# A change to a kernel

A Trainium2 kernel in raw Bass. Each change is traced through the code before it is run; then its result is given, and at the end why.

## The inputs

From the reference program:

~~~python
kernel_name = 'mk_early_fusion_d2_tok_img768_r4_2fbfd4'
~~~

The reference program's inputs, by name, type and shape:

~~~text
x: float32 [16, 3, 96, 96]
txt: float32 [16, 77, 192]
L0_tok_conv_w: float32 [192, 3, 16, 16]
L0_tok_conv_b: float32 [192]
L0_tok_pos_table: float32 [1024, 192]
L0_attn_memory: float32 [8, 192]
L0_attn_Wq: float32 [192, 192]
L0_attn_bq: float32 [192]
L0_attn_Wk: float32 [192, 192]
L0_attn_bk: float32 [192]
L0_attn_Wv: float32 [192, 192]
L0_attn_bv: float32 [192]
L0_attn_Wo: float32 [192, 192]
L0_attn_bo: float32 [192]
L0_ffn_scale: float32 [192]
L0_ffn_gate_w: float32 [16, 192]
L0_ffn_gate_b: float32 [16]
L0_ffn_w1: float32 [16, 192, 384]
L0_ffn_b1: float32 [16, 384]
L0_ffn_w2: float32 [16, 192, 192]
L0_ffn_b2: float32 [16, 192]
L1_attn_w_qkv: float32 [576, 192]
L1_attn_w_g0: float32 [288, 96]
L1_attn_w_g1: float32 [288, 96]
L1_attn_w_proj: float32 [192, 192]
L1_attn_b_proj: float32 [192]
L1_ffn_wq: float32 [192, 192]
L1_ffn_bq: float32 [192]
L1_ffn_wk: float32 [192, 192]
L1_ffn_bk: float32 [192]
L1_ffn_wv: float32 [192, 192]
L1_ffn_bv: float32 [192]
L1_ffn_wo: float32 [192, 192]
L1_ffn_bo: float32 [192]
L1_ffn_ln1_g: float32 [192]
L1_ffn_ln1_b: float32 [192]
L1_ffn_ln2_g: float32 [192]
L1_ffn_ln2_b: float32 [192]
L1_ffn_fc1_w: float32 [768, 192]
L1_ffn_fc1_b: float32 [768]
L1_ffn_fc2_w: float32 [192, 768]
L1_ffn_fc2_b: float32 [192]
L1_ffn_r_ln_g: float32 [192]
L1_ffn_r_ln_b: float32 [192]
L1_ffn_r_in_w: float32 [128, 192]
L1_ffn_r_in_b: float32 [128]
L1_ffn_r_o1_w: float32 [128, 256]
L1_ffn_r_o1_b: float32 [128]
L1_ffn_r_o2_w: float32 [64, 128]
L1_ffn_r_o2_b: float32 [64]
L1_ffn_r_o3_w: float32 [4, 64]
L1_ffn_r_o3_b: float32 [4]
L1_ffn_lra_down: float32 [3, 64, 192]
L1_ffn_lra_up: float32 [3, 192, 64]
~~~

## The kernel

This version passes the check below. Parts that the changes do not touch are left out, as marked.

~~~python
from contextlib import ExitStack
import numpy as np
import concourse.bass as bass
from concourse import mybir
ALU = mybir.AluOpType
ACT = mybir.ActivationFunctionType
AX = mybir.AxisListType
F32 = mybir.dt.float32
F32R = mybir.dt.float32r
U32 = mybir.dt.uint32
I32 = mybir.dt.int32
B = 16
# ... lines 13 to 24 left out
E, TOPK, I = 16, 4, 192
# ... lines 26 to 30 left out
        self.sem, self.per = sem, per
# ... lines 32 to 45 left out
def done(s, it, n):
    return s.sem, s.per * (it + 1) + n + 1
def before(n, ring, per):
    return n - ring if n >= ring else max(m for m in range(per) if m % ring == n % ring) - per
def credit(eng, *sems):
    for s in sems:
        eng.sem_inc(s.sem, s.per)
def settle(eng, S):
    eng.sem_inc(S.settled, 1)
# ... lines 55 to 80 left out
class X:
    rows = 128
    halves = 2
    steps = STEPS // halves
    tokens = B // halves * N
    cap = tokens + rows
    blocks = (tokens * TOPK + E * (rows - 1)) // rows
    wide = 3 * I
    spare = blocks - -(-tokens * TOPK // rows)
    dump = E * cap
# ... lines 91 to 101 stand in the diff
    nx, t0, at = X.blocks, TABLE * h, slice(X.blocks * h, X.blocks * (h + 1))
    if part == 0:
        nv.tensor_tensor(S.tat[:, h, :], T.full[0:1, h, :], S.bands[0:1, h, :], ALU.add).then_inc(S.tails_ok, 1)
        nv.tensor_tensor(T.over, bc(T.full[:, h, :].unsqueeze(2), [N, E, E]), bc(S.steps[0:N, :].unsqueeze(1), [N, E, E]), ALU.is_gt
                         ).then_inc(S.table, 1)
        dve.wait_ge(S.table, t0 + 2)
        nv.tensor_reduce(T.nb[:], T.over, AX.X, ALU.add).then_inc(S.table, 1)
        dve.wait_ge(S.table, t0 + 3)
        nv.tensor_tensor(T.below, S.upto[0:N, :, :], bc(T.nb[:].unsqueeze(1), [N, E, E]), ALU.mult).then_inc(S.table, 1)
        dve.wait_ge(S.table, t0 + 4)
        nv.tensor_reduce(T.cum[:], T.below, AX.X, ALU.add).then_inc(S.table, 1)
    if part == 1:
        dve.wait_ge(S.table, t0 + 5)
        nv.tensor_tensor(T.le[:], bc(T.cum[0:1, :].unsqueeze(1), [1, nx, E]), bc(S.iota[0:1, 0:nx].unsqueeze(2), [1, nx, E]), ALU.is_le
                         ).then_inc(S.table, 1)
        dve.wait_ge(S.table, t0 + 6)
        nv.tensor_reduce(T.eb[:], T.le[:], AX.X, ALU.add).then_inc(S.table, 1)
        dve.wait_ge(S.table, t0 + 7)
        nv.tensor_tensor(T.le[:], T.le[:], bc(T.cum[0:1, :].unsqueeze(1), [1, nx, E]), ALU.mult).then_inc(S.table, 1)
    if part == 2:
        dve.wait_ge(S.table, t0 + 8)
        nv.tensor_reduce(T.start[:], T.le[:], AX.X, ALU.max).then_inc(S.table, 1)
        nv.tensor_scalar(T.ew[:], T.eb[:], float(E - 1), float(X.wide), ALU.min, ALU.mult).then_inc(S.table, 1)
        nv.tensor_tensor(T.first[:], T.cum[:], T.nb[:], ALU.subtract).then_inc(S.table, 1)
        dve.wait_ge(S.table, t0 + 11)
        nv.scalar_tensor_tensor(out=S.shift[:, h, :], in0=T.first[:], scalar=float(X.rows), in1=S.bands[0:N, h, :], op0=ALU.mult,
                                op1=ALU.subtract).then_inc(S.shift_ok, 1)
        nv.tensor_tensor(T.inner[:], S.iota[0:1, 0:nx], T.start[:], ALU.subtract).then_inc(S.table, 1)
        nv.tensor_copy(S.wat[:, at], T.ew[:]).then_inc(S.table_ok, 1)
        dve.wait_ge(S.table, t0 + 12)
        nv.tensor_scalar(T.inner[:], T.inner[:], float(X.rows), None, ALU.mult).then_inc(S.table, 1)
        dve.wait_ge(S.table, t0 + 13)
        nv.scalar_tensor_tensor(out=T.row[:], in0=T.eb[:], scalar=float(X.cap), in1=T.inner[:], op0=ALU.mult, op1=ALU.add
                                ).then_inc(S.table, 1)
        dve.wait_ge(S.table, t0 + 14)
        nv.tensor_scalar(S.rat[:, at], T.row[:], float(h * X.half), None, ALU.add).then_inc(S.table_ok, 1)
def scattered(nc, dram, S, it, c0, c1):
    for c in range(c0, c1):
        j, k = it * G + c // TOPK, c % TOPK
        nc.gpsimd.indirect_dma_start(
            out=dram.xs, out_offset=bass.IndirectOffsetOnAxis(ap=S.pos[:, j, k:k + 1], axis=0),
            in_=S.t[:, j, :], in_offset=None).then_inc(S.sent[it], 16)
def collected(nc, pool, dram, S, it, c0, c1):
    if it >= 2:
        pool.wait_ge(S.mixed, G * TOPK * (it - 1))
    for c in range(c0, c1):
        j, k = c // TOPK, c % TOPK
        nc.gpsimd.indirect_dma_start(
            out=S.yk[:, it % 2, j, k, :], out_offset=None, in_=dram.ys[it // X.steps],
            in_offset=bass.IndirectOffsetOnAxis(ap=S.place[:, it * G + j, k:k + 1], axis=0)).then_inc(S.got[it], 16)
# ... lines 152 to 179 left out
def attn0_phase(nc, dram, S):
    with ExitStack() as ctx:
        def sb(name, shape, dt=F32):
            return ctx.enter_context(nc.sbuf_tensor("a0_" + name, shape, dt))
        def sem(name, per):
            return counted(nc, ctx, "a0_" + name, per)
# ... lines 186 to 190 left out
        S.w1h, S.w1l = sb("w1h", [LO, 3 * D], F32R), sb("w1l", [LO, 3 * D], F32R)
        S.w2hh, S.w2l = sb("w2hh", [2 * HI, 3 * D], F32R), sb("w2l", [HI, 3 * D], F32R)
# ... lines 193 to 202 left out
        e4, s4, r4, w4 = sb("e4", [N, G, TOPK]), sb("s4", [N, G]), sb("r4", [N, G]), sb("w4", [N, G, TOPK])
# ... lines 204 to 208 left out
        SC, PT, O1, O2, H0, H1 = range(6)
        att = Tiles(nc, ctx, "a0_att", bank[3:6], ["dve", "act", "act", "dve", "dve", "dve"])
        T1, T2, LG, RK = range(4)
        rout = Tiles(nc, ctx, "a0_rout", bank[6:8], ["act", "dve", "dve", "dve"])
        mean1_ok, mean2_ok = sem("mean1_ok", 2 * G), sem("mean2_ok", 2 * G)
        rstd1_ok, root2_ok = sem("rstd1_ok", 2), sem("root2_ok", 6)
# ... lines 215 to 222 stand in the diff
        patches = S.wa[:, 0:n_patches].rearrange("p (s k n) -> p s k n", s=STEPS, k=KT)
        conv = S.wa[:, n_patches:n_patches + n_conv].rearrange("p (k n) -> p k n", k=KT)
        pos = S.wa[0:ODD + NP, n_patches + n_conv:n_patches + n_conv + D]
        convb = S.wa[0:ODD + NP, n_patches + n_conv + D:n_patches + n_conv + 2 * D]
        one = lambda name: ctx.enter_context(nc.semaphore("a0_" + name))
        patches_in, txt_in = [one(f"patches_in{i}") for i in range(STEPS)], [one(f"txt_in{i}") for i in range(STEPS)]
        pos_in, pos_ok, tok_ps, tok_ok, ident0, later_in = (one(n) for n in ("pos_in", "pos_ok", "tok_ps", "tok_ok", "ident0", "later_in"))
        block = ctx.enter_context(nc.Block())
        def rows(it):
            return S.H[0:N, :, :].rearrange("p b d -> p (b d)")[:, bass.ds(it * (G * D), G * D)].rearrange(
# ... lines 233 to 237 left out
        def steps(eng, lead, body, tail):
# ... lines 239 to 241 left out
            tail(STEPS - 1)
        @block.tensor
        def _(pe):
# ... lines 245 to 267 left out
            def qk(it):
                pe.wait_ge(*proj.copied(it, X1))
                pe.wait_ge(*proj.copied(it, X2))
                for n, col in ((Q1, w.q), (K1, w.k)):
                    for half, (c0, c1) in enumerate(((0, LO), (LO, D))):
                        pe.wait_ge(*proj.free(it, n + half))
                        o = images(proj.bank(n + half)[0:c1 - c0, 0:G * NK])
# ... lines 275 to 301 left out
            def p_transposed(it):
                pe.wait_ge(*done(p_ok, it, 0))
                pe.wait_ge(*att.free(it, PT))
                for j in range(G):
                    m = nc.tensor.transpose(att.bank(PT)[0:NK, j * N:(j + 1) * N], p[:, j, :], S.ident[0:N, 0:N])
                m.then_inc(att.filled.sem, 1)
# ... lines 308 to 326 left out
            def logits(it):
                pe.wait_ge(*rout.copied(it, T1))
                pe.wait_ge(*rout.copied(it, T2))
                pe.wait_ge(*rout.free(it, LG))
                for j in range(G):
                    o = rout.bank(LG)[0:N, j * E:(j + 1) * E]
                    mm(o, tS1[:, j, :], S.w0a[:, w.g:w.g + E], start=True, stop=False)
                    m = mm(o, tS2[0:HI + 1, j, :], S.w0b[:, w.g:w.g + E], start=False, stop=True)
                m.then_inc(rout.filled.sem, 1)
            def ranks(it):
                pe.wait_ge(*done(picked, it, MASK))
                pe.wait_ge(*done(picked, it, CARRY + G - 1))
                pe.wait_ge(*rout.free(it, RK))
                o = rout.bank(RK)[0:N, 0:G * E]
                mm(o, S.ahead[0:N, 0:N], mask[:].rearrange("p g e -> p (g e)"), start=True, stop=False)
                mm(o, S.ones[0:N, 0:N], carry[:].rearrange("p g e -> p (g e)"), start=False, stop=True
                   ).then_inc(rout.filled.sem, 1)
# ... lines 344 to 359 left out
            def t_transposed(it):
                if it == X.steps:
                    pe.wait_ge(S.table, 1)
                pe.wait_ge(*rout.free(it, T2))
                pe.wait_ge(*rout.free(it, T1))
                for m, c0, c1 in ((T1, 0, LO), (T2, LO, D)):
                    for j in range(G):
                        if m == T1:
                            pe.wait_ge(*done((t_ok, ta_ok)[j // 2], it, j % 2))
                        i = nc.tensor.transpose(rout.bank(m)[0:c1 - c0, j * N:(j + 1) * N], t[:, it * G + j, c0:c1], S.ident[0:N, 0:N])
                    i.then_inc(rout.filled.sem, 1)
# ... lines 371 to 387 stand in the diff
                    counts(it // X.steps - 1)
            def tail(it):
                t_transposed(it)
                logits(it)
                ranks(it)
                counts(X.halves - 1)
            steps(pe, lead, body, tail)
        @block.scalar
        def _(act):
            credit(act, *(ts.outs["act"] for ts in (proj, att, rout)), exp_ok, xh_ok, ta_ok, hx_ok, e4x_ok)
# ... lines 398 to 413 left out
            def x_high(it):
                act.wait_ge(*done(proj.filled, it, X1))
                cp(c1h[:, :, 0:N], images(proj.bank(X1)[0:LO, 0:GN]), ACT.Copy).then_inc(xh_ok.sem, 1)
                act.wait_ge(*done(proj.filled, it, X2))
                cp(c2s[0:HI, :, 0:N], images(proj.bank(X2)[0:HI, 0:GN]), ACT.Copy).then_inc(xh_ok.sem, 1)
            def rows_out(it):
                act.wait_ge(*done(root2_ok, it, 5))
                for j in (2, 3):
                    cp(t[:, it * G + j, :], S.H[0:N, it * G + j, :], ACT.Identity, scale=rs2[:, 1, j:j + 1], bias=nm[:, 1, j:j + 1]
                       ).then_inc(ta_ok.sem, 1)
# ... lines 424 to 436 left out
            def v_copy(it):
                act.wait_ge(*done(proj.filled, it, V1))
                act.wait_ge(*done(att.filled, it, O2 - att.filled.per))
                cp(v[:, 2:4, :], proj.bank(V1)[0:NK, 0:2 * D].rearrange("p (g n) -> p g n", g=2), ACT.Copy
                   ).then_inc(proj.out(V1), 1)
            def exp(it):
                act.wait_ge(*att.copied(it, SC))
                cp(p[:], p[:], ACT.Exp, scale=float(D) ** -0.5).then_inc(exp_ok.sem, 1)
            def p_copy(it):
                act.wait_ge(*done(att.filled, it, PT))
                cp(pT[:], images(att.bank(PT)[0:NK, 0:GN]), ACT.Copy).then_inc(att.out(PT), 1)
# ... lines 448 to 450 left out
            def t_copy(it):
                act.wait_ge(*done(rout.filled, it, T1))
                act.wait_ge(*done(rout.filled, it, LG - rout.filled.per))
                cp(tS1[:], images(rout.bank(T1)[0:LO, 0:GN]), ACT.Identity, scale=S.c0a[:, w.cs:w.cs + 1]
                   ).then_inc(rout.out(T1), 1)
            def top_exp(it):
                act.wait_ge(*done(picked, it, E4))
                cp(e4[:], e4[:], ACT.Exp).then_inc(e4x_ok.sem, 1)
            def shifted():
                act.wait_ge(S.experts_in, 16 * 9)
                lin = S.wb[HI:HI + 1, :].rearrange("p (e f) -> p e f", e=E)[:, :, I:2 * I]
                cp(lin, lin, ACT.Copy, bias=1.0).then_inc(S.shifted, 1)
            def lead():
                loads()
                whole()
# ... lines 466 to 482 stand in the diff
                    keep(it - 1)
                o_copy(it)
                if not first:
                    top_exp(it - 1)
                if it == 2:
                    shifted()
            def tail(it):
                rows_out(it)
                t_copy(it)
# ... lines 492 to 494 left out
            steps(act, lead, body, tail)
        @block.gpsimd
        def _(pool):
            credit(pool, rstd1_ok, root2_ok)
            ts, tt = nc.gpsimd.tensor_scalar, nc.gpsimd.tensor_tensor
            def constants():
# ... lines 501 to 508 left out
                for h in range(X.halves):
                    ts(S.bands[:, h, :], S.iota[:, 0:E], float(X.cap), float(h * X.half), ALU.mult, ALU.add).then_inc(S.consts_ok, 1)
                ts(S.steps[:], S.iota[:, 0:E], float(X.rows), None, ALU.mult).then_inc(S.consts_ok, 1)
# ... lines 512 to 530 left out
            def root2(it):
                pool.wait_ge(*done(mean2_ok, it, 2 * G - 1))
                pool.wait_ge(*done(hx_ok, it, -1))
                ts(ve2[:, 0, :], mv2[:, :, 1], 1.0, EPS, ALU.mult, ALU.add).then_inc(root2_ok.sem, 1)
                ts(ve2[:, 1, :], mv2[:, :, 1], 1.0 + EPS, EPS * EPS, ALU.mult, ALU.add).then_inc(root2_ok.sem, 1)
                pool.wait_ge(*done(root2_ok, it, 1))
                tt(rs2[:], ve2[:], S.mhalf[0:N, :].rearrange("p (r g) -> p r g", r=2), ALU.pow).then_inc(root2_ok.sem, 1)
                pool.wait_ge(*done(root2_ok, it, 2))
                tt(mc[:], bc(mv2[:, :, 0].unsqueeze(1), [N, 2, G]), rs2[:], ALU.mult).then_inc(root2_ok.sem, 1)
                ts(up1[:], rs2[:, 0, :], 1.0, None, ALU.add).then_inc(root2_ok.sem, 1)
                pool.wait_ge(*done(root2_ok, it, 3))
                ts(nm[:], mc[:], -1.0, None, ALU.mult).then_inc(root2_ok.sem, 1)
            def scatter(it, c0, c1):
                pool.wait_ge(*done(picked, it, POS))
                scattered(nc, dram, S, it, c0, c1)
# ... lines 546 to 567 stand in the diff
                for j in range(G):
                    nv.bn_stats(st[:, j, :], src[:, j, :]).then_inc(m_ok.sem, 1)
                dve.wait_ge(*done(m_ok, it, G - 1))
                for j in range(G):
                    nv.bn_aggr(m[:, j, :], st[:, j, :]).then_inc(m_ok.sem, 1)
            def norm(it, m, m_ok, r, r_ok, out, ok):
                src = rows(it)
# ... lines 575 to 590 left out
            def mean1(it):
                dve.wait_ge(tok_ok, 2 * (it + 1))
                dve.wait_ge(txt_in[it], 16)
                mean(it, stats, mv, mean1_ok)
            def norm1(it):
                dve.wait_ge(*done(proj.filled, it, X2 - proj.filled.per))
                norm(it, mv, mean1_ok, rstd, rstd1_ok, xn, xn_ok)
# ... lines 598 to 621 left out
            def v_copy(it):
                dve.wait_ge(*done(att.filled, it, O2 - att.filled.per))
                dve.wait_ge(*done(proj.filled, it, V0))
                nv.tensor_copy(v[:, 0:2, :], proj.bank(V0)[0:NK, 0:2 * D].rearrange("p (g n) -> p g n", g=2)
                               ).then_inc(proj.out(V0), 1)
            def softmax_in(it):
                sc = images(att.bank(SC)[0:N, 0:G * NK])
                dve.wait_ge(*done(att.filled, it, SC))
                nv.tensor_reduce(mx[:], sc, AX.X, ALU.max).then_inc(mx_ok.sem, 1)
                dve.wait_ge(*done(mx_ok, it, 0))
                dve.wait_ge(*done(att.filled, it, PT - att.filled.per))
                nv.tensor_tensor(p[:], sc, bc(mx[:].unsqueeze(2), [N, G, NK]), ALU.subtract).then_inc(att.out(SC), 1)
            def softmax_out(it):
                dve.wait_ge(*done(exp_ok, it, 0))
                nv.tensor_reduce(rs[:], p[:], AX.X, ALU.add).then_inc(sum_ok.sem, 1)
                dve.wait_ge(*done(sum_ok, it, 0))
                nv.reciprocal(ri[:], rs[:]).then_inc(rec_ok.sem, 1)
                dve.wait_ge(*done(rec_ok, it, 0))
                nv.tensor_tensor(p[:], p[:], bc(ri[:].unsqueeze(2), [N, G, NK]), ALU.mult).then_inc(p_ok.sem, 1)
# ... lines 641 to 644 left out
            def residual(it):
                hg = rows(it)
# ... lines 647 to 654 left out
            def rows_out(it):
                dve.wait_ge(*done(mean2_ok, it, 2 * G - 1))
                dve.wait_ge(*done(root2_ok, it, 2))
                for j in (0, 1):
                    nv.tensor_scalar(t[:, it * G + j, :], S.H[0:N, it * G + j, :], mv2[:, j, 0:1], rs2[:, 1, j:j + 1],
                                     ALU.subtract, ALU.mult).then_inc(t_ok.sem, 1)
            def t_copy(it):
                dve.wait_ge(*done(rout.filled, it, T2))
                dve.wait_ge(*done(rout.filled, it, LG - rout.filled.per))
                nv.tensor_scalar(tS2[0:HI, :, :], images(rout.bank(T2)[0:HI, 0:GN]), S.c0b[:, w.cs:w.cs + 1], None, ALU.mult
                                 ).then_inc(rout.out(T2), 1)
            def top4(it):
                dve.wait_ge(*done(rout.filled, it, LG))
                nv.tensor_copy(g[:], images(rout.bank(LG)[0:N, 0:G * E])).then_inc(rout.out(LG), 1)
                dve.wait_ge(*rout.copied(it, LG))
                for j in range(G):
                    nv.max(top[:, j, :], g[:, j, :]).then_inc(picked.sem, 1)
                dve.wait_ge(*done(picked, it, TOP + G - 1))
                nv.tensor_tensor(e4[:], top[:, :, 0:TOPK], bc(top[:, :, 0:1], [N, G, TOPK]), ALU.subtract
                                 ).then_inc(picked.sem, 1)
                for j in range(G):
                    nv.max_index(idx[:, j, :], top[:, j, :], g[:, j, :]).then_inc(picked.sem, 1)
                dve.wait_ge(*done(picked, it, IDX + G - 1))
                nv.tensor_copy(idxf[:], idx[:, :, 0:TOPK]).then_inc(picked.sem, 1)
            def chosen(it):
                dve.wait_ge(*done(picked, it, IDXF))
                nv.tensor_tensor(oh(it), bc(S.iota[0:N, 0:E].unsqueeze(1).unsqueeze(3), [N, G, E, TOPK]),
                                 bc(idxf[:].unsqueeze(2), [N, G, E, TOPK]), ALU.is_equal).then_inc(picked.sem, 1)
                dve.wait_ge(*done(picked, it, OH))
                dve.wait_ge(*done(rout.filled, it, RK - rout.filled.per))
                nv.tensor_reduce(mask[:], oh(it), AX.X, ALU.add).then_inc(picked.sem, 1)
                if it % X.steps:
                    nv.tensor_copy(carry[:, 0, :], count[:]).then_inc(picked.sem, 1)
                else:
                    nv.memset(carry[:, 0, :], 0.0).then_inc(picked.sem, 1)
                dve.wait_ge(*done(picked, it, MASK))
                for j in range(1, G):
                    dve.wait_ge(*done(picked, it, CARRY + j - 1))
                    nv.tensor_tensor(carry[:, j, :], carry[:, j - 1, :], mask[:, j - 1, :], ALU.add).then_inc(picked.sem, 1)
                dve.wait_ge(*done(picked, it, CARRY + G - 1))
                i = nv.tensor_tensor(count[:], carry[:, G - 1, :], mask[:, G - 1, :], ALU.add)
                if it % X.steps == X.steps - 1:
# ... lines 697 to 708 stand in the diff
                                 ).then_inc(rout.out(RK), 1)
                dve.wait_ge(*rout.copied(it, RK))
                nv.tensor_tensor(ohs[:], oh(it), bc(slot[:].unsqueeze(3), [N, G, E, TOPK]), ALU.mult).then_inc(picked.sem, 1)
                dve.wait_ge(*done(picked, it, OHS))
                nv.tensor_reduce(S.posf[:, it * G:(it + 1) * G, :], ohs[:].rearrange("p g e k -> p g k e"), AX.X, ALU.add).then_inc(picked.sem, 1)
                dve.wait_ge(*done(picked, it, POSF))
                nv.tensor_copy(S.pos[:, it * G:(it + 1) * G, :], S.posf[:, it * G:(it + 1) * G, :]).then_inc(picked.sem, 1)
# ... lines 716 to 719 left out
            def lead():
                positioned()
                embedded(0)
                mean1(0)
                embedded(1)
                rest()
                norm1(0)
                embedded(2)
                x_low(0)
                embedded(3)
# ... lines 730 to 758 stand in the diff
                    full(it // X.steps - 1)
                if last:
                    for part in range(3):
                        block_table(nc, dve, S, 0, part)
            def tail(it):
                mean2(it)
                rows_out(it)
                t_copy(it)
                top4(it)
                chosen(it)
                weights(it)
                positions(it)
                full(X.halves - 1)
                dve.wait_ge(*done(picked, STEPS - 1, POS))
            steps(dve, lead, body, tail)
        @block.sync
        def _(sp):
            sp.dma_start(conv, dram.conv).then_inc(patches_in[0], 16)
            for i in range(STEPS):
                sp.dma_start(patches[:, i, :, :], dram.patches[:, i, :, :]).then_inc(patches_in[i], 16)
                sp.dma_start(S.H[NP:N, i * G:(i + 1) * G, :], dram.txt[i * G:(i + 1) * G, :, :].rearrange("b t d -> t b d")
                             ).then_inc(txt_in[i], 16)
            for c in (3, 2, 1, 0):
                e = slice(c * 4 * X.wide, (c + 1) * 4 * X.wide)
                if c == 2:
                    sp.wait_ge(tok_ps, STEPS)
                    sp.wait_ge(tok_ok, 2 * STEPS)
                sp.dma_start(S.wa[:, e], dram.wa[:, e]).then_inc(S.experts_in, 16)
                sp.dma_start(S.wb[0:HI, e], dram.wb[0:HI, e]).then_inc(S.experts_in, 16)
            sp.dma_start(S.wb[HI:HI + 1, :], dram.wb[HI:HI + 1, :]).then_inc(S.experts_in, 16)
            sp.wait_ge(S.consts_ok, S.n_consts)
            for h in range(X.halves):
                for i in range(X.spare):
                    r0 = h * X.half + X.dump + i * X.rows
                    sp.dma_start(dram.xs[r0:r0 + X.rows, :], S.zeros[:]).then_inc(S.zeroed, 16)
            tails(sp, dram, S, 0, 0, E)
def experts_phase(nc, dram, S):
    LIMIT, ALPHA = 7.0, 1.702
    SIG_LIMIT = float(1.0 / (1.0 + np.exp(-ALPHA * LIMIT)))
    R, NB = X.rows, X.halves * X.blocks
# ... lines 799 to 801 left out
    with ExitStack() as ctx:
        def sb(name, shape, dt=F32):
            return ctx.enter_context(nc.sbuf_tensor("ex_" + name, shape, dt))
        def sem(name):
            return ctx.enter_context(nc.semaphore("ex_" + name))
# ... lines 807 to 811 left out
        up = [ctx.enter_context(nc.psum_tensor(f"ex_up{i}", [128, 2, 512], F32)) for i in range(2)]
# ... lines 813 to 822 left out
        def _(sp):
            def load(b):
                row = sp.value_load(S.rat[0:1, b:b + 1], min_val=0, max_val=X.last)
                if b >= RING:
                    sp.wait_ge(xt_ps, (b - RING) // 2 + 1)
                sp.dma_start(xb[:, b % RING, :], dram.xs[bass.ds(row, R), :]).then_inc(x_in[b % RING], 16)
            def store(b):
                sp.wait_ge(y_ok, b // 2 + 1)
                sp.dma_start(dram.ys[b // HB][b % HB * R:(b % HB + 1) * R, :], yb[:, b % RING, :]).then_inc(y_out[b % RING], 16)
            def ready(h):
                sp.wait_ge(S.table_ok, 2 * (h + 1))
                sp.wait_ge(S.zeroed, 16 * (X.halves * X.spare + E * (h + 1)))
                for it in range(X.steps * h, X.steps * (h + 1)):
                    sp.wait_ge(S.sent[it], 16 * G * TOPK)
            ready(0)
# ... lines 838 to 845 stand in the diff
                    load(b + RING)
                if b % 2 and b >= 5:
                    store(b - 5)
                    store(b - 4)
            for b in range(NB - 4, NB):
                store(b)
            for s in range(RING):
                sp.wait_ge(y_out[s], 16 * -(-(NB - s) // RING))
        @block.tensor
        def _(pe):
# ... lines 856 to 869 left out
            def widened(p):
                for h in range(2):
                    b = 2 * p + h
                    at_weight[b] = pe.value_load(S.wat[0:1, b:b + 1], min_val=0, max_val=(E - 1) * X.wide)
# ... lines 874 to 879 left out
                for h in range(2):
                    w, t = at_weight[2 * p + h], slice(h * R, (h + 1) * R)
                    o = up[p % 2][:, h, 0:2 * I]
                    mm(o, x1[:, p % 3, t], S.wa[:, bass.ds(w, 2 * I)], start=True, stop=False)
                    m = mm(o, x2[:, p % 3, t], S.wb[:, bass.ds(w, 2 * I)], start=False, stop=True)
# ... lines 885 to 895 left out
            def narrowed(p):
# ... lines 897 to 900 left out
                for h in range(2):
                    w, t = at_weight.pop(2 * p + h) + 2 * I, slice(h * R, (h + 1) * R)
                    o = yp[:, h * D:(h + 1) * D]
                    mm(o, a1[:, p % 2, t], S.wa[:, bass.ds(w, D)], start=True, stop=False)
                    m = mm(o, a2[:, p % 2, t], S.wb[:, bass.ds(w, D)], start=False, stop=True)
# ... lines 906 to 922 left out
        def _(act):
# ... lines 924 to 942 left out
                cp(yb[:, s:s + 2, :], yp[:, 0:2 * D].rearrange("p (h d) -> p h d", h=2), ACT.Copy).then_inc(y_ok, 1)
            x_copy(0)
            x_copy(1)
            sigmoid(0)
            for p in range(NPAIR):
                if p + 1 < NPAIR:
# ... lines 949 to 954 stand in the diff
        @block.vector
        def _(dve):
            nv = nc.vector
            def gated(p):
                dve.wait_ge(up_ps, p + 1)
                dve.wait_ge(sg_ok, p + 1)
# ... lines 961 to 981 left out
            def places(h):
                dve.wait_ge(S.shift_ok, h + 1)
                js = slice(h * BH, (h + 1) * BH)
                nv.tensor_tensor(ohy, S.oh[:, js, :, :], bc(S.shift[:, h, :].unsqueeze(1).unsqueeze(3), [N, BH, E, TOPK]), ALU.mult
                                 ).then_inc(place, 1)
                dve.wait_ge(place, 3 * h + 1)
                nv.tensor_reduce(moved[:], ohy.rearrange("p g e k -> p g k e"), AX.X, ALU.add).then_inc(place, 1)
                dve.wait_ge(place, 3 * h + 2)
# ... lines 990 to 1002 stand in the diff
                    mixed(nc, dve, S, 0, p - (NPAIR - 7))
        @block.gpsimd
        def _(pool):
            for it in range(X.steps, STEPS):
                scattered(nc, dram, S, it, 0, G * TOPK)
# ... lines 1008 to 1012 left out
def attn1_phase(nc, dram, S):
# ... lines 1014 to 1017 left out
    NU = len(UNITS)
# ... lines 1019 to 1022 left out
    with ExitStack() as ctx:
        def sb(name, shape, dt=F32):
            return ctx.enter_context(nc.sbuf_tensor("a1_" + name, shape, dt))
        def sem(name, per):
            return counted(nc, ctx, "a1_" + name, per)
# ... lines 1028 to 1047 left out
        mx_ok, exp_ok = sem("mx_ok", NU), sem("exp_ok", NU)
        sum_ok, rec_ok, nrm_ok = sem("sum_ok", 2), sem("rec_ok", 2), sem("nrm_ok", 2)
# ... lines 1050 to 1054 left out
        def rows(it):
            return S.H[0:N, :, :].rearrange("p b d -> p (b d)")[:, bass.ds(it * (G * D), G * D)].rearrange(
                "p (b d) -> p b d", b=G)
        def steps(eng, lead, body, tail):
# ... lines 1059 to 1061 left out
            tail(STEPS - 1)
# ... lines 1063 to 1065 left out
        def _(sp):
            for t, src in S.late_loads:
                sp.dma_start(t, src).then_inc(S.late_in, 16)
            sp.wait_ge(S.late_in, 16 * len(S.late_loads))
        @block.tensor
        def _(pe):
# ... lines 1072 to 1245 left out
            def tail(it):
                late_o(it)
                late_h(it)
            steps(pe, lead, body, tail)
        @block.scalar
        def _(act):
# ... lines 1252 to 1260 left out
            def exp(it, n):
                act.wait_ge(*units.copied(it, n))
                pp = p[:, n % SLOTS, :, :]
                cp(pp, pp, ACT.Exp, scale=SCALE).then_inc(exp_ok.sem, 1)
# ... lines 1265 to 1268 left out
            def lead():
# ... lines 1270 to 1273 left out
                for n in range(AHEAD):
                    exp(0, n)
                evac(0, proj, Q1, q[:, 1, :], 128)
                pre_v(0)
            def body(it, first, last):
                for n in range(NU):
                    act.wait_ge(*done(pt_ps, it, n))
                    cp(pT[:, n % 3, :, :], PT[0:N, 0:GN], ACT.Copy).then_inc(pt_out.sem, 1)
                    if n + AHEAD < NU or not last:
                        exp(*unit(it, n + AHEAD))
# ... lines 1284 to 1328 left out
        def _(dve):
            credit(dve, mean_ok, xn_ok, proj.outs["dve"], group.outs["dve"], units.outs["dve"], mx_ok, sum_ok, rec_ok,
# ... lines 1331 to 1335 left out
            def stat(it):
                hg = rows(it)
# ... lines 1338 to 1342 left out
            def norm(it):
                hg = rows(it)
# ... lines 1345 to 1358 left out
            def softmax_in(it, n):
                sc = images(units.bank(n)[0:N, 0:GN])
                dve.wait_ge(*done(units.filled, it, n))
                nv.tensor_reduce(mx[:, n % 2, :], sc, AX.X, ALU.max).then_inc(mx_ok.sem, 1)
                dve.wait_ge(*done(mx_ok, it, n))
# ... lines 1364 to 1366 left out
            def normalise(it, i):
# ... lines 1368 to 1370 left out
                nv.tensor_reduce(rs[:], pp, AX.X, ALU.add).then_inc(sum_ok.sem, 1)
                dve.wait_ge(*done(sum_ok, it, i))
                nv.reciprocal(ri[:], rs[:]).then_inc(rec_ok.sem, 1)
                dve.wait_ge(*done(rec_ok, it, i))
# ... lines 1375 to 1380 left out
            def divide(it, g):
                tile = O[0:N, :].rearrange("p (g h d) -> p g h d", g=G, h=HQ)
                dve.wait_ge(*done(back_ps, it, g))
                nv.reciprocal(den[:], tile[:, :, :, HD]).then_inc(den_ok.sem, 1)
# ... lines 1385 to 1394 left out
            def late_h(it):
                for h in range(2):
                    dve.wait_ge(*done(group.filled, it, HH0 + h))
                    hh = rows(it)[:, 2 * h:2 * h + 2, :]
# ... lines 1399 to 1458 left out
            def tail(it):
                late_o(it)
                late_h(it)
            steps(dve, lead, body, tail)
def ffn1_phase(nc, dram, S):
    HEADS, HD, MLP, RHD = 12, D // 12, 768, 128
    NU, KF = HEADS, MLP // 128
# ... lines 1466 to 1468 left out
    with ExitStack() as ctx:
        def sb(name, shape, dt=F32):
            return ctx.enter_context(nc.sbuf_tensor("f_" + name, shape, dt))
        def sem(name, per):
            return counted(nc, ctx, "f_" + name, per)
# ... lines 1474 to 1501 left out
        mx_ok, exp_ok = sem("mx_ok", NU), sem("exp_ok", NU)
# ... lines 1503 to 1509 left out
        def rows(it):
            return S.H[0:N, :, :].rearrange("p b d -> p (b d)")[:, bass.ds(it * (G * D), G * D)].rearrange(
                "p (b d) -> p b d", b=G)
        def steps(eng, lead, body, tail):
            lead()
            body(0, True, False)
            with eng.Fori(1, STEPS - 1) as it:
                body(it, False, False)
            body(STEPS - 1, False, True)
            tail(STEPS - 1)
# ... lines 1520 to 1522 left out
        def _(sp):
            credit(sp, stored)
            def store(it):
                sp.wait_ge(*late.copied(it, UP + 1))
                settle(sp, S)
                sp.dma_start(dram.out[bass.ds(it * G, G), :, :].rearrange("b t d -> t b d"), rows(it)).then_inc(stored.sem, 16)
# ... lines 1529 to 1531 left out
            steps(sp, lambda: None, body, store)
            sp.wait_ge(*done(stored, STEPS - 1, 15))
        @block.tensor
        def _(pe):
            credit(pe, proj.filled, late.filled, units.filled, pt_ps, pv_ps, back_ps)
            mm = nc.tensor.matmul
            def linear(o, lo, hi, xs):
                mm(o, lo, xs[0], start=True, stop=False)
                return mm(o, hi, xs[1], start=False, stop=True)
# ... lines 1541 to 1752 left out
            def tail(it):
# ... lines 1754 to 1764 left out
            steps(pe, lead, body, tail)
        @block.scalar
        def _(act):
# ... lines 1768 to 1797 left out
            def exp(it, n):
                act.wait_ge(*units.copied(it, n))
                pp = p[:, n % (AHEAD + 1), :, :]
                cp(pp, pp, ACT.Exp, scale=float(HD) ** -0.5).then_inc(exp_ok.sem, 1)
# ... lines 1802 to 1811 left out
            def lead():
# ... lines 1813 to 1819 left out
                for n in range(AHEAD):
                    exp(0, n)
            def body(it, first, last):
                for n in range(NU):
# ... lines 1824 to 1827 left out
                    if n + AHEAD < NU or not last:
                        exp(*unit(it, n + AHEAD))
# ... lines 1830 to 1857 left out
            def tail(it):
# ... lines 1859 to 1864 left out
            steps(act, lead, body, tail)
        @block.gpsimd
        def _(pool):
# ... lines 1868 to 1884 left out
            def out(it):
                pool.wait_ge(*done(out_ok, it, G - 1))
                hg = rows(it)
# ... lines 1888 to 1903 left out
            def tail(it):
                power(it, 2)
                out(it)
            steps(pool, lead, body, tail)
        @block.vector
        def _(dve):
            credit(dve, *mean_ok, x_ok, z_ok, y_ok, proj.outs["dve"], late.outs["dve"], units.outs["dve"],
                   gm_ok, gs_ok, bit_ok, nb_ok, sel_ok, mx_ok, den_ok, o_ok, hh_ok, out_ok)
# ... lines 1912 to 1930 left out
            def pre_x(it):
                dve.wait_ge(*done(xmid_ok, it, -1))
                norm(it, 0, rows(it), xnext, x_ok)
# ... lines 1934 to 1945 left out
            def pre_mean(it):
                dve.wait_ge(*proj.copied(it, R))
                nv.tensor_reduce(gm[:], e[:, :, 1:N], AX.X, ALU.add).then_inc(gm_ok.sem, 1)
# ... lines 1949 to 1958 left out
            def softmax_in(it, n):
                sc = images(units.bank(n)[0:N, 0:GN])
                dve.wait_ge(*done(units.filled, it, n))
                nv.tensor_reduce(mx[:, n % 2, :], sc, AX.X, ALU.max).then_inc(mx_ok.sem, 1)
                dve.wait_ge(*done(mx_ok, it, n))
# ... lines 1964 to 1980 left out
            def divide(it, g):
                tile = O[0:N, :].rearrange("p (g h d) -> p g h d", g=G, h=HQ)
                dve.wait_ge(*done(back_ps, it, g))
                nv.reciprocal(den[:], tile[:, :, :, HD]).then_inc(den_ok.sem, 1)
# ... lines 1985 to 2033 left out
            def late_up(it):
                dve.wait_ge(*done(hx_ok, it, 0))
                for h in range(2):
                    dve.wait_ge(*done(late.filled, it, UP + h))
                    hj = rows(it)[:, 2 * h:2 * h + 2, :]
# ... lines 2039 to 2049 left out
            def body(it, first, last):
                for n in range(NU):
# ... lines 2052 to 2057 left out
                    if n == 0 and not last:
                        stat(it + 1, 0, rows(it + 1))
# ... lines 2060 to 2101 left out
            def tail(it):
# ... lines 2103 to 2113 left out
            steps(dve, lead, body, tail)
def program(nc, dram):
    with ExitStack() as ctx:
        def sb(name, shape, dt=F32):
            return ctx.enter_context(nc.sbuf_tensor(name, shape, dt))
        S = Names()
        S.H = sb("H", [128, B, D])
        S.ident, S.iota, S.mhalf = sb("ident", [128, 128]), sb("iota", [128, X.blocks]), sb("mhalf", [128, 8])
        S.bands = sb("bands", [128, X.halves, E])
        S.steps, S.upto = sb("bsteps", [128, E]), sb("upto", [128, E, E])
        S.ahead, S.ones = sb("ahead", [N, N]), sb("ones", [N, N])
        S.consts_ok = ctx.enter_context(nc.semaphore("consts_ok"))
        S.settled = ctx.enter_context(nc.semaphore("settled"))
        S.weights_in = ctx.enter_context(nc.semaphore("weights_in"))
        o0 = dram.w0a.shape[1]
        S.w0a, S.w0b = sb("w0a", [LO, o0]), sb("w0b", [HI + 1, o0])
        S.c0a, S.c0b = sb("c0a", [LO, 4]), sb("c0b", [HI, 4])
        S.mem1, S.mem2 = sb("mem1", [LO, M]), sb("mem2", [HI, M])
        S.a0_o2, S.a0_tS2 = sb("a0_o2", [HI + 1, G, N]), sb("a0_tS2", [HI + 33, G, N])
        S.place, S.w4 = sb("place", [N, B, TOPK], U32), sb("shares", [N, B, TOPK])
        S.count_ok, S.shift_ok, S.place_ok, S.tails_ok, S.table_ok, S.zeroed, S.experts_in, S.mixed, S.shifted, S.count_ps, S.table = (ctx.enter_context(nc.semaphore(n)) for n in (
            "count_ok", "shift_ok", "place_ok", "tails_ok", "table_ok", "zeroed", "experts_in", "mixed", "shifted", "count_ps", "table"))
        S.sent, S.got = ([ctx.enter_context(nc.semaphore(f"{n}{i}")) for i in range(STEPS)] for n in ("sent", "got"))
        S.w1w, S.w1g = sb("w1w", [D // 2 + 1, 2, 512 + 2 * D]), sb("w1g", [D // 2, 2, 3 * D // 2])
        S.a1_v, S.a1_out1 = sb("a1_v", [N, G, 8, 32]), sb("a1_out1", [D // 2 + 1, GN])
        S.work = sb("work", [128, 2 * G * TOPK * D])
        S.yk = S.work[0:N, :].rearrange("p (r g k d) -> p r g k d", r=2, g=G, k=TOPK)
        with ExitStack() as early:
            def eb(name, shape, dt=F32):
                return early.enter_context(nc.sbuf_tensor("e_" + name, shape, dt))
# ... lines 2144 to 2146 left out
            S.ex_x2, S.ex_a2 = eb("ex_x2", [HI + 1, 3, 2 * X.rows]), eb("ex_a2", [HI + 1, 2, 2 * X.rows])
            S.tat, S.zeros = eb("tat", [1, X.halves, E], I32), eb("zeros", [X.rows, D])
            S.t = eb("t", [N, B, D])
            T = S.tb = Names()
# ... lines 2151 to 2158 left out
            S.fills += [(S.ones[:], 1.0), (S.zeros[:], 0.0), (S.ex_x2[HI:HI + 1, :, :], 1.0), (S.ex_a2[HI:HI + 1, :, :], 1.0)]
# ... lines 2160 to 2166 left out
        S.w4a, S.w4b = sb("w4a", [LO, W4.width]), sb("w4b", [2 * HI, W4.width])
        S.c4a, S.c4b = sb("c4a", [LO, 22]), sb("c4b", [HI, 7])
        S.ro1, S.ro2, S.ro3 = sb("ro1", [128, 2, 128]), sb("ro2", [128, 64]), sb("ro3", [65, 4])
        S.fc2, S.fc2b, S.ones1 = sb("fc2", [128, 6, D]), sb("fc2b", [1, D]), sb("ones1", [1, N])
        S.f_xa2, S.f_o2, S.f_h2 = sb("f_xa2", [2 * HI, GN]), sb("f_o2", [HI + 1, GN]), sb("f_h2", [65, GN])
        S.f_v = sb("f_v", [N, G, 12, 32])
        S.late_fill = [(S.f_v[:], 0.0), (S.f_o2[HI:HI + 1, :], 1.0), (S.f_h2[64:65, :], 1.0),
                       (S.f_v[:, :, :, D // 12:D // 12 + 1], 1.0), (S.ones1[:], 1.0)]
        S.late_loads = [(t[:], d) for t, d in ((S.w4a, dram.w4a), (S.w4b, dram.w4b), (S.c4a, dram.c4a), (S.c4b, dram.c4b),
                                               (S.ro1, dram.ro1), (S.ro2, dram.ro2), (S.ro3, dram.ro3), (S.fc2, dram.fc2),
                                               (S.fc2b, dram.fc2b))]
        S.late_fill_ok = ctx.enter_context(nc.semaphore("late_fill_ok"))
        S.early_ok = ctx.enter_context(nc.semaphore("early_ok"))
        S.e_stats, S.e_mv, S.e_veps, S.e_rstd = sb("e_stats", [N, G, 6]), sb("e_mv", [N, G, 2]), sb("e_veps", [N, G]), sb("e_rstd", [N, G])
        S.e_x, S.e_z = sb("e_x", [N, G, D]), sb("e_z", [N, G, D])
        S.late_in = ctx.enter_context(nc.semaphore("late_in"))
        attn1_phase(nc, dram, S)
        ffn1_phase(nc, dram, S)
def kernel(**inputs):
# ... lines 2186 to 2189 left out
    arrays, dram = {}, Names()
    def give(name, x):
        x = np.ascontiguousarray(x)
        arrays["in_" + name] = x
        return nc.dram_tensor("in_" + name, x.shape, mybir.dt.from_np(x.dtype), kind="ExternalInput").ap()
    patches = a["x"].reshape(B, CHANNELS, GRID, PATCH, GRID, PATCH).transpose(1, 3, 5, 0, 2, 4).reshape(-1, 128, B * NP)
    dram.patches = give("patches", patches.reshape(-1, 128, STEPS, G * NP).transpose(1, 2, 0, 3))
    dram.conv = give("conv", a["L0_tok_conv_w"].reshape(D, -1).T.reshape(-1, 128, D).transpose(1, 0, 2))
    dram.conv_b = give("conv_b", a["L0_tok_conv_b"][None])
# ... lines 2199 to 2203 left out
    dram.pos = give("pos", a["L0_tok_pos_table"][ids])
    dram.txt = give("txt", a["txt"])
    def halves(*cols):
        rows = np.concatenate([np.concatenate([m, b[None]]) for m, b in cols], axis=1)
        return rows[0:LO], rows[LO:D + 1]
    z = np.zeros(D, np.float32)
    w0 = halves((a["L0_attn_Wq"], z), (a["L0_attn_Wk"], z), (a["L0_attn_Wv"], a["L0_attn_bv"]),
                (a["L0_attn_Wo"], a["L0_attn_bo"]), (a["L0_ffn_gate_w"].T, a["L0_ffn_gate_b"]))
    dram.w0a, dram.w0b = give("w0a", w0[0]), give("w0b", w0[1])
    c0 = np.stack([a["L0_attn_bq"], a["L0_attn_bk"], a["L0_ffn_scale"], a["L0_attn_bv"]], axis=1)
    dram.c0a, dram.c0b = give("c0a", c0[0:LO]), give("c0b", c0[LO:D])
    dram.mem = give("mem", a["L0_attn_memory"].T)
# ... lines 2216 to 2218 left out
    dram.wa, dram.wb = give("wa", wx[0:LO]), give("wb", wx[LO:D + 1])
    def heads(m, n, wd):
        m = m.reshape(m.shape[0], n, -1)
        return np.concatenate([m, np.zeros((*m.shape[0:2], wd - m.shape[2]), np.float32)], axis=2).reshape(m.shape[0], n * wd)
    qkv = a["L1_attn_w_qkv"].T
    rows = np.concatenate([heads(qkv[:, 0:D], 8, 32), heads(qkv[:, D:2 * D], 8, 32), qkv[:, 2 * D:],
                           a["L1_attn_w_proj"].T], axis=1)
    bias = np.concatenate([np.zeros(512 + D, np.float32), a["L1_attn_b_proj"]])[None]
    GDIM = D // 2
    dram.w1w = give("w1w", np.stack([np.concatenate([rows[0:GDIM], np.zeros_like(bias)]), np.concatenate([rows[GDIM:], bias])], axis=1))
    dram.w1g = give("w1g", np.stack([a["L1_attn_w_g0"].T, a["L1_attn_w_g1"].T], axis=1))
    f = {n[len("L1_ffn_"):]: v for n, v in a.items() if n.startswith("L1_ffn_")}
    none = lambda n: np.zeros(n, np.float32)
# ... lines 2232 to 2234 left out
    rows = np.concatenate([f["r_in_w"].T, strips(f["wq"].T), strips(f["wk"].T), f["wv"].T, f["wo"].T, f["fc1_w"].T, down, up], axis=1)
    twice = np.concatenate([rows[LO:D], rows[LO:D]])
    twice[HI, W4.o:W4.o + D] = f["bo"]
    dram.w4a, dram.w4b = give("w4a", rows[0:LO]), give("w4b", twice)
# ... lines 2239 to 2241 left out
    dram.c4a = give("c4a", np.concatenate([per_feature[0:LO], *other], axis=1))
    dram.c4b = give("c4b", np.concatenate([per_feature[LO:D], f["bv"][LO:D, None]], axis=1))
    dram.ro1 = give("ro1", f["r_o1_w"].T.reshape(2, 128, 128).transpose(1, 0, 2))
    dram.ro2 = give("ro2", f["r_o2_w"].T)
    dram.ro3 = give("ro3", np.concatenate([f["r_o3_w"].T, f["r_o3_b"][None]]))
    dram.fc2 = give("fc2", f["fc2_w"].T.reshape(6, 128, D).transpose(1, 0, 2))
    dram.fc2b = give("fc2b", f["fc2_b"][None])
    dram.xs = nc.dram_tensor("xs_scratch", [X.halves * X.half, D], F32, kind="Internal").ap()
    dram.ys = [nc.dram_tensor(f"ys{h}_scratch", [X.blocks * X.rows, D], F32, kind="Internal").ap() for h in range(X.halves)]
    dram.out = nc.dram_tensor("out_0", [B, N, D], F32, kind="ExternalOutput").ap()
# ... lines 2252 to 2254 left out
~~~

## The check

Each version is built for the chip and then run in the instruction-level simulator with its race detector on. The run must end, and the outputs must be finite and agree with the reference within bounds. A version can fail by a data race, a semaphore race, a deadlock, NaN or inf, wrong values, a read of memory that it has not written, or a refusal by the build. The simulator fills memory that was never written with NaN and refuses most reads of bytes that still belong to an earlier tile.

## Change 1, to the kernel above

~~~diff
--- before.py
+++ after.py
@@ -91,11 +91,11 @@
     half = dump + spare * rows
     last = halves * half - rows
     RING = 6
-def tails(sp, dram, S, h, e0, e1):
-    sp.wait_ge(S.tails_ok, h + 1)
+def tails(eng, dram, S, h, e0, e1):
+    eng.wait_ge(S.tails_ok, h + 1)
     for e in range(e0, e1):
-        tail = sp.value_load(S.tat[0:1, h, e:e + 1], min_val=0, max_val=h * X.half + X.dump)
-        sp.dma_start(dram.xs[bass.ds(tail, X.rows), :], S.zeros[:]).then_inc(S.zeroed, 16)
+        tail = eng.value_load(S.tat[0:1, h, e:e + 1], min_val=0, max_val=h * X.half + X.dump)
+        eng.dma_start(dram.xs[bass.ds(tail, X.rows), :], S.zeros[:]).then_inc(S.zeroed, 16)
 TABLE = 14
 def block_table(nc, dve, S, h, part):
     nv, T = nc.vector, S.tb
@@ -215,8 +215,9 @@
         xn_ok, xh_ok, t_ok, ta_ok, hx_ok = sem("xn_ok", G), sem("xh_ok", 2), sem("t_ok", 2), sem("ta_ok", 2), sem("hx_ok", G)
         whole_ok, rest_ok = (ctx.enter_context(nc.semaphore("a0_" + n)) for n in ("whole_ok", "rest_ok"))
         mx_ok, exp_ok, sum_ok, rec_ok, p_ok = (sem(n, 1) for n in ("mx_ok", "exp_ok", "sum_ok", "rec_ok", "p_ok"))
-        TOP, E4, IDX, IDXF, OH, MASK, CARRY, S4, R4, SHARE, OHS, POSF, POS, PICKS = 0, 4, 5, 9, 10, 11, 12, 16, 17, 18, 19, 20, 21, 22
-        picked, e4x_ok = sem("picked", PICKS), sem("e4x_ok", 1)
+        TOP, E4, IDX, IDXF, OH, MASK, CARRY, OHS, POSF, POS, PICKS = 0, 4, 5, 9, 10, 11, 12, 16, 17, 18, 19
+        S4, R4, SHARE = range(3)
+        picked, e4x_ok, shared_out = sem("picked", PICKS), sem("e4x_ok", 1), sem("shared_out", 3)
         KT = CHANNELS * PATCH * PATCH // 128
         ODD = 64
         n_patches, n_conv = STEPS * KT * G * NP, KT * D
@@ -371,17 +372,19 @@
             def body(it, first, last):
                 scores(it)
                 values(it)
+                if not first:
+                    t_transposed(it - 1)
                 if not last:
                     transposed(it + 1, proj, X1, xn, xn_ok)
+                p_transposed(it)
                 if not first:
-                    t_transposed(it - 1)
-                p_transposed(it)
+                    logits(it - 1)
+                if it == 1:
+                    ranks(0)
                 if not last:
                     qk(it + 1)
-                if not first:
-                    logits(it - 1)
                 attended(it)
-                if not first:
+                if it > 1:
                     ranks(it - 1)
                 projected(it)
                 if not first and it % X.steps == 0:
@@ -466,17 +469,17 @@
                 x_high(0)
                 qk_copy(0)
             def body(it, first, last):
+                exp(it)
+                if not first:
+                    rows_out(it - 1)
                 v_copy(it)
-                exp(it)
+                if not first:
+                    t_copy(it - 1)
+                if not last:
+                    x_high(it + 1)
+                p_copy(it)
                 if it == 1:
                     later_loads()
-                if not first:
-                    rows_out(it - 1)
-                if not last:
-                    x_high(it + 1)
-                if not first:
-                    t_copy(it - 1)
-                p_copy(it)
                 if not last:
                     qk_copy(it + 1)
                 if not first:
@@ -546,22 +549,21 @@
             constants()
             root1(0)
             root1(1)
+            root2(0)
             root1(2)
-            root2(0)
+            scatter(0, 0, 5)
+            root2(1)
             root1(3)
-            scatter(0, 0, 2)
-            root2(1)
-            scatter(0, 2, 13)
+            scatter(0, 5, 16)
             root2(2)
-            scatter(0, 13, 16)
-            scatter(1, 0, 7)
+            scatter(1, 0, 11)
             root2(3)
-            scatter(1, 7, 16)
+            scatter(1, 11, 16)
             pool.wait_ge(*done(picked, STEPS - 1, POS))
         @block.vector
         def _(dve):
             credit(dve, mean1_ok, mean2_ok, xn_ok, t_ok, *(ts.outs["dve"] for ts in (proj, att, rout)),
-                   mx_ok, sum_ok, rec_ok, p_ok, picked)
+                   mx_ok, sum_ok, rec_ok, p_ok, picked, shared_out)
             nv = nc.vector
             def mean(it, st, m, m_ok):
                 src = rows(it)
@@ -697,12 +699,12 @@
                     i.then_inc(S.count_ok, 1)
             def weights(it):
                 dve.wait_ge(*done(e4x_ok, it, 0))
-                nv.tensor_reduce(s4[:], e4[:], AX.X, ALU.add).then_inc(picked.sem, 1)
-                dve.wait_ge(*done(picked, it, S4))
-                nv.reciprocal(r4[:], s4[:]).then_inc(picked.sem, 1)
-                dve.wait_ge(*done(picked, it, R4))
+                nv.tensor_reduce(s4[:], e4[:], AX.X, ALU.add).then_inc(shared_out.sem, 1)
+                dve.wait_ge(*done(shared_out, it, S4))
+                nv.reciprocal(r4[:], s4[:]).then_inc(shared_out.sem, 1)
+                dve.wait_ge(*done(shared_out, it, R4))
                 nv.tensor_tensor(S.w4[:, it * G:(it + 1) * G, :], e4[:], bc(r4[:].unsqueeze(2), [N, G, TOPK]), ALU.mult
-                                 ).then_inc(picked.sem, 1)
+                                 ).then_inc(shared_out.sem, 1)
             def positions(it):
                 dve.wait_ge(*done(rout.filled, it, RK))
                 nv.tensor_tensor(slot[:], images(rout.bank(RK)[0:N, 0:G * E]), bc(S.bands[0:N, it // X.steps, :].unsqueeze(1), [N, G, E]), ALU.add
@@ -730,29 +732,32 @@
                 qk_copy(0)
                 dve.wait_ge(S.consts_ok, S.n_consts)
             def body(it, first, last):
-                if not last:
-                    mean1(it + 1)
                 if not first:
                     mean2(it - 1)
                 if not last:
-                    norm1(it + 1)
+                    mean1(it + 1)
                 softmax_in(it)
-                v_copy(it)
                 if not first:
                     rows_out(it - 1)
+                if not last:
+                    norm1(it + 1)
+                v_copy(it)
                 softmax_out(it)
+                if not first:
+                    t_copy(it - 1)
                 if not last:
                     x_low(it + 1)
                 if not first:
-                    t_copy(it - 1)
+                    top4(it - 1)
+                    chosen(it - 1)
+                if it == 1:
+                    positions(0)
                 if not last:
                     qk_copy(it + 1)
-                if not first:
-                    top4(it - 1)
-                    chosen(it - 1)
                 o_copy(it)
                 if not first:
                     weights(it - 1)
+                if it > 1:
                     positions(it - 1)
                 residual(it)
                 if not first and it % X.steps == 0:
@@ -838,8 +843,6 @@
             for b in range(RING):
                 load(b)
             for b in range(NB):
-                if b % 2 and b < 2 * E:
-                    tails(sp, dram, S, 1, b // 2, b // 2 + 1)
                 if b + RING == HB:
                     ready(1)
                 if b + RING < NB:
@@ -949,6 +952,8 @@
                     sigmoid(p + 1)
                 if p + 2 < NPAIR:
                     x_copy(p + 2)
+                if p < E:
+                    tails(act, dram, S, 1, p, p + 1)
                 if p:
                     y_copy(p - 1)
             y_copy(NPAIR - 1)
@@ -990,13 +995,13 @@
                 nv.tensor_tensor(placef[:], moved[:], S.posf[:, js, :], ALU.add).then_inc(place, 1)
                 dve.wait_ge(place, 3 * h + 3)
                 nv.tensor_copy(S.place[:, js, :], placef[:]).then_inc(S.place_ok, 1)
+            for part in range(3):
+                block_table(nc, dve, S, 1, part)
             gated(0)
             for p in range(NPAIR):
                 if p + 1 < NPAIR:
                     gated(p + 1)
                 a_copy(p)
-                if p in (1, 3, 5):
-                    block_table(nc, dve, S, 1, p // 2)
                 if p in (7, 9):
                     places(p // 2 - 3)
                 if NPAIR - 7 <= p < NPAIR - 7 + TOPK:
~~~

### Trace

1. Hunks in order.
 - `tails`: the issuing engine becomes a parameter. Touches `S.tat`, `S.zeroed`, `dram.xs`.
 - Semaphores: `S4, R4, SHARE` leave `picked`, `PICKS` falls from 22 to 19, `shared_out` has per 3.
 - PE body: `t_transposed`, `p_transposed`, `logits` move, and `ranks(0)` comes earlier (PSUM rings proj, att, rout).
 - ACT body: `exp` and `rows_out` come first, `t_copy` before `x_high`, and `later_loads` after `p_copy`.
 - Pool: `root2` and `scatter` are interleaved differently.
 - DVE: `shared_out` gets its credit, `weights` uses it, and the body is reordered.
 - Experts: SP loses the half-1 tails, ACT issues them for p < 16, and DVE builds the whole half-1 table before `gated(0)`.

2. `picked` numbering. Per step the increments are 4 `max`, E4 (4), four `max_index` (5..8), IDXF 9, OH 10, MASK 11, four carries 12..15, OHS 16, POSF 17, POS 18. That is 19, equal to `PICKS`. `weights` makes three increments on `shared_out`, per 3, waited at 0 and 1. The credit line lists `shared_out`, so `done(shared_out, 0, S4)` is 3 + 0 + 1 = 4, met by credit plus the reduce. With `positions(0)` ahead of `weights(0)` no index shifts, because the two now count separately. This closes.

3. Rout ring, banks 6 and 7: T1 and LG share bank 6, T2 and RK share bank 7. PE order stays T1, T2, LG, RK in every step. Trip 1: `t_transposed(0)`, `logits(0)`, `ranks(0)`. Trip 2: `t_transposed(1)`, `logits(1)`, `ranks(1)` later. T2 of step 1 needs RK of step 0 copied, done by `positions(0)` in DVE trip 1. T2 of step 2 needs `positions(1)`, in DVE trip 2, and PE asks for it in trip 3. `t_transposed(2)` also waits `S.table` at 1, from `full(0)` at the end of DVE trip 2. No cycle.

4. Trip 1 across engines.
 - PE `t_transposed(0)` needs DVE `rows_out(0)`, after `softmax_in(1)`, and ACT `rows_out(0)`, after `exp(1)`. Of PE's work in this trip both need only `scores(1)`, already issued.
 - `transposed(2)` needs `norm1(2)` and the V banks free. DVE runs `norm1(2)`, then `v_copy(1)`; ACT runs `v_copy(1)` before `t_copy(0)`.
 - `p_transposed(1)` needs `softmax_out(1)`, next on DVE.
 - `logits(0)` needs both `t_copy(0)`, which need only T1 and T2 filled.
 - DVE `x_low(2)` needs transposes already issued. `top4(0)` needs LG, `ranks(0)` needs `chosen(0)`, and `positions(0)` needs RK. These meet in that order.
 - `qk(2)` needs `x_high(2)` and `x_low(2)`, both earlier. `attended(1)` needs `p_copy(1)`, before ACT `qk_copy(2)`.
 The trip completes.

5. Trips 0, 2 and 3. Trip 0 lacks the router half: `transposed(1)` waits `norm1(1)`, which needs `root1(1)`, second on Pool. In trip 2 DVE reaches `weights(1)` after `o_copy(2)`, and ACT reaches `top_exp(1)` after its own `o_copy(2)`; PE `ranks(1)` follows `attended(2)`, and DVE `positions(1)` comes after. Trip 3 has no next-step work. No wait points backwards.

6. Pool. `root2(0)` needs `mean2(0)`, now first in DVE trip 1, and `root1(2)` needs `mean1(2)`, second. DVE `rows_out(0)` needs the former and `norm1(2)` the latter: same order. `scatter(0, 0, 5)` waits POS of step 0 in trip 1, before DVE asks for `root2(1)` in trip 2. `root2(1)` before `root1(3)` matches `mean2(1)` before `mean1(3)`. `scatter(1, 0, 11)` needs `positions(1)` of trip 2; `root2(3)` is needed only in the tail. Scatter counts: 5 + 11 = 16 and 11 + 5 = 16, so `S.sent` totals are unchanged.

7. Does scatter read `S.t` before it is written? It waits POS, which depends on RK, LG and the transposes, and `t_transposed` waits all four `t_ok`/`ta_ok`. Closed.

8. Overwrites after the reorder. `x_high(it + 1)` writes `c1h` after X1 is filled, issued behind `values(it)`; the Trainium skill states that MATMULs complete in program order, so the old reads are over. ACT `t_copy` still waits the previous LG. `softmax_in` waits the previous PT before writing `p`. `chosen` waits the previous RK before writing `mask`.

9. `mean2(it - 1)` now directly follows `residual(it - 1)` between trips 0 and 1, where `mean1` with its waits used to sit. Is the write to `S.H` complete before `bn_stats` reads it? The Trainium skill says the DRAIN does not make a same-engine read-after-write safe. The body of `mean2` and the end of `residual` are in left-out lines, so whether a wait on the H copies stands there cannot be read. It stays a risk, not a finding.

10. `S.w4` of step 3 was once covered by the final `picked` POS wait and now counts on `shared_out`. Its DVE write precedes every `positions(3)` instruction on a strict FIFO engine, whose later POS increment is awaited. The same in-order reliance appears on `count`, whose write in even steps has no increment. Closed.

11. ACT tails. `value_load` of int32 `S.tat` and a plain fp32 DMA from `S.zeros` suit ACT, an HWDGE issuer by the Trainium skill's DMA page. The wait is `tails_ok >= 2`, raised by DVE in half-1 part 0 before `gated(0)`, needing no ACT work. Destinations are half-1 rows past each expert's count, disjoint from its scatters.

12. Can the new `S.zeroed` increments satisfy `ready(0)` early? It waits 16 * (2 * spare + 16). ACT first runs `x_copy(0)`, which copies transposed rows loaded by SP after `ready(0)`; its wait lines are left out, but that data chain puts the increments behind `ready(0)`. `ready(1)` waits the full total, so mixing queues cannot mislead it.

13. Can `ready(1)` hang? It stands at b = HB - 6. The former SP loop issued its last tail at b = 31 before that wait, so the passing code implies HB >= 37. ACT at p = 15 first does `x_copy(17)`, blocks 34 and 35, loaded at b = 28 and 29. `y_copy(13)` comes after tails(14), and its ring slots need blocks 20 and 21 stored, done at b = 25. All sixteen tails are issued without `ready(1)`. No deadlock.

14. Half-1 table up front. `t0` is 14; `full(1)` brings `S.table` to 15, the `over` op to 16, matching `t0 + 2`, and the last increment reaches 28. Slices `at`, `S.shift[:, 1]` and `S.tat[:, 1]` are disjoint from half 0. `table_ok` was already 2 before this phase, so `ready(0)` is not confused. Part 0 reads `T.full[.., 1, ..]` early without its own wait on 15; by the printed lines ordering rests on the boundary between the two Blocks, across which SBUF and PSUM are reused too. How that boundary is built is not printed, so a small risk remains.

15. Weighing. No printed line gives a cycle, wrong count or illegal operand. The riskiest new access by printed lines is the ACT-issued tails, closed by `tails_ok` and the full `S.zeroed` total in `ready(1)`. The remaining risks are DVE read-after-write races at `mean2` and `T.full`, depending on unseen lines. The forecast is a pass, with a data race as the main alternative.

Verdict before the run: it passes the check (chance of passing: 69 in 100).

### Result

The version passed the check. It also gave the right result on a Trainium2 chip.

## Why change 1 passed

A near version deadlocked:

~~~text
DeadlockException: Deadlock detected!
simulate(): machine quiescent with 10 timeline(s) still parked — deadlock:
  Core 0: DVE waits for an instruction of its own.
  The program has branches, so an instruction said to be still to come may never run.
  Core 0: DVE is stuck at I-1266 (TensorReduce, kernel.py:714): a0_picked (Sem147) is 39 and must be >= 42. DVE I-1266 (TensorReduce, kernel.py:714) would add 1, but DVE is stuck at it; 70 more instructions would add to it.
[cut]
~~~

From that version to this one:

~~~diff
--- before.py
+++ after.py
@@ -216,6 +216,7 @@
         whole_ok, rest_ok = (ctx.enter_context(nc.semaphore("a0_" + n)) for n in ("whole_ok", "rest_ok"))
         mx_ok, exp_ok, sum_ok, rec_ok, p_ok = (sem(n, 1) for n in ("mx_ok", "exp_ok", "sum_ok", "rec_ok", "p_ok"))
-        TOP, E4, IDX, IDXF, OH, MASK, CARRY, S4, R4, SHARE, OHS, POSF, POS, PICKS = 0, 4, 5, 9, 10, 11, 12, 16, 17, 18, 19, 20, 21, 22
-        picked, e4x_ok = sem("picked", PICKS), sem("e4x_ok", 1)
+        TOP, E4, IDX, IDXF, OH, MASK, CARRY, OHS, POSF, POS, PICKS = 0, 4, 5, 9, 10, 11, 12, 16, 17, 18, 19
+        S4, R4, SHARE = range(3)
+        picked, e4x_ok, shared_out = sem("picked", PICKS), sem("e4x_ok", 1), sem("shared_out", 3)
         KT = CHANNELS * PATCH * PATCH // 128
         ODD = 64
@@ -563,5 +564,5 @@
         def _(dve):
             credit(dve, mean1_ok, mean2_ok, xn_ok, t_ok, *(ts.outs["dve"] for ts in (proj, att, rout)),
-                   mx_ok, sum_ok, rec_ok, p_ok, picked)
+                   mx_ok, sum_ok, rec_ok, p_ok, picked, shared_out)
             nv = nc.vector
             def mean(it, st, m, m_ok):
@@ -699,10 +700,10 @@
             def weights(it):
                 dve.wait_ge(*done(e4x_ok, it, 0))
-                nv.tensor_reduce(s4[:], e4[:], AX.X, ALU.add).then_inc(picked.sem, 1)
-                dve.wait_ge(*done(picked, it, S4))
-                nv.reciprocal(r4[:], s4[:]).then_inc(picked.sem, 1)
-                dve.wait_ge(*done(picked, it, R4))
+                nv.tensor_reduce(s4[:], e4[:], AX.X, ALU.add).then_inc(shared_out.sem, 1)
+                dve.wait_ge(*done(shared_out, it, S4))
+                nv.reciprocal(r4[:], s4[:]).then_inc(shared_out.sem, 1)
+                dve.wait_ge(*done(shared_out, it, R4))
                 nv.tensor_tensor(S.w4[:, it * G:(it + 1) * G, :], e4[:], bc(r4[:].unsqueeze(2), [N, G, TOPK]), ALU.mult
-                                 ).then_inc(picked.sem, 1)
+                                 ).then_inc(shared_out.sem, 1)
             def positions(it):
                 dve.wait_ge(*done(rout.filled, it, RK))
~~~

The place that could most easily have broken is the new `positions(0)` before `weights(0)` in DVE trip 1. A counting wait is met only when enough increments have happened, whichever they are, and an increment issued behind the wait on the same engine cannot be among them.

The near version keeps `S4, R4, SHARE` at 16 to 18 on `picked`, with OHS at 19 and `PICKS` at 22. After the credit of 22, the 16 increments of TOP through CARRY and the one at OHS give 39. `dve.wait_ge(*done(picked, it, OHS))` asks for 22 + 19 + 1 = 42. The missing three stand in `weights(0)`, later on the same DVE queue, so DVE waits for itself. The message shows exactly 39 and 42, stuck at a TensorReduce, which the arithmetic identifies as the POSF reduce in `positions`.

Here the three go to `shared_out`, and `PICKS` is 19. The same wait asks for 19 + 16 + 1 = 36, and the credit plus 17 increments gives 36. `done(shared_out, 0, S4)` is 4, from the credit of 3 plus the reduce, because `shared_out` is in `credit(dve, ...)`. In the kernel before the change, `weights` always ran before `positions`, so the old numbering matched issue order. The rule comes from the code, in `done` and `credit`, and the message confirms it.

The trace in hindsight. Step 2 decided it: "no index shifts, because the two now count separately" names the real protection, though step 15 ranks the ACT tails as the riskiest access instead. The recounts agree: 19 `picked` increments, `t0 + 2` = 16, final `S.table` 28, HB >= 37.

Step 9 (`mean2` after `residual`), step 12 (the waits of `x_copy`) and step 14 (the read of `T.full`) rested on left-out lines. The pass, with the race detector on, settles those doubts for the simulated run; the lines that order them remain unprinted. For the chip there is one right result, which does not prove that every such order is enforced. The near version on a chip: not run.

To carry over. When a change moves one group of instructions ahead of another on the same engine and both count on one semaphore by fixed index, recount the value each wait can see in the new issue order, and check that a group split off has its own period and initial credit.
